# A change to a kernel

A Trainium2 kernel in raw Bass. Each change is traced through the code before it is run; then its result is given, and at the end why.

## The inputs

From the reference program:

~~~python
kernel_name = 'mk_gnn_resnorm_d4_gnn_r8_aa80c3'
~~~

The reference program's inputs, by name, type and shape:

~~~text
x: float32 [256, 768]
src: int32 [4352]
dst: int32 [4352]
edge_type_3: int32 [4352]
edge_type_34: int32 [4352]
L0_gnn_query_embs: float32 [8, 64, 768]
L0_gnn_W_rel1: float32 [3, 768, 768]
L0_gnn_W_root1: float32 [768, 768]
L0_gnn_b1: float32 [768]
L0_gnn_W_rel2: float32 [3, 768, 768]
L0_gnn_W_root2: float32 [768, 768]
L0_gnn_b2: float32 [768]
L0_gnn_Wg: float32 [768, 1536]
L0_gnn_bg: float32 [768]
L0_gnn_Wq: float32 [768, 1536]
L0_gnn_bq: float32 [768]
L1_gnn_W: float32 [768, 768]
L1_gnn_b: float32 [768]
L2_gnn_W1: float32 [3, 768, 768]
L2_gnn_q1: float32 [768, 4]
L2_gnn_k1: float32 [768, 4]
L2_gnn_b1: float32 [768]
L2_gnn_W2: float32 [3, 768, 768]
L2_gnn_q2: float32 [768, 1]
L2_gnn_k2: float32 [768, 1]
L2_gnn_b2: float32 [768]
L3_gnn_W_rel: float32 [34, 768, 768]
L3_gnn_W_root: float32 [768, 768]
L3_gnn_b_rgcn: float32 [768]
L3_gnn_W_gcn: float32 [768, 768]
L3_gnn_b_gcn: float32 [768]
~~~

## The kernel

This version passes the check below. Parts that the changes do not touch are left out, as marked.

~~~python
from contextlib import ExitStack
from itertools import product
import concourse.bass as bass
from concourse import mybir
P = 128
F32 = mybir.dt.float32
F32R = mybir.dt.float32r
BF16 = mybir.dt.bfloat16
I32 = mybir.dt.int32
ALU = mybir.AluOpType
ACT = mybir.ActivationFunctionType
AX = mybir.AxisListType
NODES, FEAT, EDGES = 256, 768, 4352
NT = NODES // P
KC = FEAT // P
EC = EDGES // P
HALF = FEAT // 2
# ... lines 18 to 25 left out
def on_pool(n):
    return n % 4 == 2
def in_psum(n):
    return n % 2 == 1
def at_banks(n):
    return 2 * ((n + 2) % 3)
def by_dve(n):
    return n - (n + 1) // 4
def by_pool(n):
    return (n + 1) // 4
R3, R34 = 3, 34
HEADS1 = 4
SLOPE, MASKED = 0.2, 1e30
CAP = 2 * P
THIRD = FEAT // 3
# ... lines 41 to 44 left out
def build(nc, A):
    with ExitStack() as ctx:
        def sb(name, shape, dt=F32):
            return ctx.enter_context(nc.sbuf_tensor(name, shape, dt))
        def sem(name):
            return ctx.enter_context(nc.semaphore(name))
        PS = ctx.enter_context(nc.psum_tensor("PS", [P, 8, 512], F32))
        at_w = (nc.sbuf_base + 63) // 64 * 64
        W = [sb(f"W{i}", [P, KC, FEAT]) for i in range(2)]
        WR = [nc.alloc_sbuf_tensor_at(f"WR{i}", [P, KC, FEAT], F32R, offset=at_w + i * KC * FEAT * 4) for i in range(2)]
        xN, xT = sb("xN", [P, NT, FEAT]), sb("xT", [P, KC, NODES])
        xTR = nc.alloc_sbuf_tensor_at("xTR", [P, KC, NODES], F32R, offset=at_w + (2 * KC + NT) * FEAT * 4)
        at_h = (nc.sbuf_base + 63) // 64 * 64
        hN, hT = sb("hN", [P, NT, FEAT]), sb("hT", [P, KC, NODES])
        biasN = sb("biasN", [P, 6, FEAT])
        S1 = nc.alloc_sbuf_tensor_at("S1", [P, EC, NODES], BF16, offset=at_h)
        SMALL = 16 * 6
        WH = [nc.alloc_sbuf_tensor_at(f"WH{i}", [P, KC, 2, P], F32R, offset=at_h + 1024 * (12 + 6 * i)) for i in range(3)]
        AI = sb("AI", [P, NT, NODES])
        base = (nc.sbuf_base + 63) // 64 * 64
        ctx.enter_context(nc.sbuf_tensor("stretch", [P, 111 * 256], F32))
        def put(name, shape, dt, at):
            return nc.alloc_sbuf_tensor_at(name, shape, dt, offset=base + int(at * 1024))
# ... lines 68 to 72 left out
        ident, ones = sb("ident", [P, P]), sb("ones", [P, P])
        iota1, iotab = sb("iota1", [P, NODES]), sb("iotab", [P, NODES], BF16)
        relid = sb("relid", [P, R34])
        keys = sb("keys", [P, 4, EC], I32)
        keyf = sb("keyf", [P, 4, EC])
        ekey = sb("ekey", [P, 2, EC])
        biasT = sb("biasT", [P, 3, KC])
        qk1 = sb("qk1", [P, KC, 2 * HEADS1])
        qkN = sb("qkN", [P, NT, R3, 2 * HEADS1])
        RC = sb("RC", [P, 2, NODES])
        stats, mv = sb("stats", [P, NT, 2, 6]), sb("mv", [P, NT, 2])
# ... lines 84 to 89 stand in the diff
            v = t[:, at:at + n]
            return v if dt == F32 else v.bitcast(dt)
        QH = [put(f"QH{h}", [P, UNITS, GATE_B, THIRD], F32R, 24 + 24 * h) for h in range(2)]
        SIGS, SIGP = (view(arena, 7936 + 1024 * i, 1024) for i in range(2))
# ... lines 94 to 97 left out
        alphaT = hqT = xT[:]
        qiN = hN
# ... lines 100 to 114 left out
        QKB = view(arena, 4608, 2 * FEAT)
        QKC = QKB.rearrange("p (f c) -> p c f", c=2)
        SEEN = [view(arena, 6144 + FEAT * i, FEAT) for i in range(4)]
        SC = [view(arena, 9216 + 768 * i, 768) for i in range(2)]
# ... lines 119 to 139 left out
        OT = [put(f"OT{j}", [P, 2, P], BF16, 107 + 0.5 * j) for j in range(2)]
# ... lines 141 to 151 left out
        bad, flag = sb("bad", [P, 2]), sb("flag", [P, 1], I32)
        rcs, rcm = sb("rcs", [P, 2, 2]), sb("rcm", [P, 2])
# ... lines 154 to 164 left out
        w_used = sem("w_used")
# ... lines 166 to 171 left out
        ai_ready, deg_summed, dinv_sd, dinv_ready = sem("ai_ready"), sem("deg_summed"), sem("dinv_sd"), sem("dinv_ready")
# ... lines 173 to 180 left out
        aq_summed = sem("aq_summed")
        relu_bias_in, xs1_hi, xs1_ready = sem("relu_bias_in"), sem("xs1_hi"), sem("xs1_ready")
        wr_hi, wr_ready, wr_used = sem("wr_hi"), sem("wr_ready"), sem("wr_used")
# ... lines 184 to 190 stand in the diff
        hs_hi, hs_ready, mt_hi = sem("hs_hi"), sem("hs_ready"), sem("mt_hi")
        wt_hi, wt_ready, wt_used, ts_ready = sem("wt_hi"), sem("wt_ready"), sem("wt_used"), sem("ts_ready")
        xr_copied, xr_turned, xrT_copied = sem("xr_copied"), sem("xr_turned"), sem("xrT_copied")
# ... lines 194 to 201 left out
        enc_done, h1_copied, rel_done = sem("enc_done"), sem("h1_copied"), sem("rel_done")
# ... lines 203 to 213 left out
        gate_w = [WgT[0:FEAT], WqT[0:FEAT], WqT[FEAT:]]
        stream = [WgT[FEAT:], A["W_root1"]] + [A["W_rel1"][r] for r in range(R3)] + gate_w
        stream += [A["W_root2"]] + [A["W_rel2"][r] for r in range(R3)] + gate_w
        stream += [A["L1_W"]] + [A["W1"][r] for r in range(R3)] + [A["W2"][r] for r in range(R3)] + [A["L3_root"]]
        FIRST34 = len(stream)
# ... lines 219 to 221 left out
        def _(sp):
# ... lines 223 to 227 left out
            for m, w in enumerate(stream):
# ... lines 229 to 245 left out
                elif m in (3, 4, 5, 6):
                    sp.wait_ge(wr_used, 3 * (m - 2))
                    sp.sem_inc(w_used, 1)
                else:
                    sp.wait_ge(w_used, m - 1)
                if m == 0:
                    for q in range(3):
                        cols = slice(q * THIRD, (q + 1) * THIRD)
                        sp.dma_start(W[0][:, :, cols], turned(w)[:, :, cols]).then_inc(w_in[0] if q == 2 else first_in[q], 16)
                else:
                    sp.dma_start(W[m % 2][:], turned(w)).then_inc(w_in[m % 2], 16)
            for n in range(2 * R34):
                r, q = divmod(n, 2)
                if n < 4:
                    if q == 0:
                        sp.wait_ge(w_used, FIRST34 - 1 + r)
# ... lines 262 to 264 left out
                sp.dma_start(W[(FIRST34 + r) % 2][:, :, cols], turned(A["L3_rel"][r])[:, :, cols]).then_inc(rel_w_in[r % 2][q], 16)
            m = FIRST34 + R34
            sp.wait_ge(w_lo, 2 * R34 - 2)
            sp.dma_start(W[m % 2][:], turned(A["L3_gcn"])).then_inc(w_in[m % 2], 16)
            for t in range(NT):
                sp.wait_ge(ln_done, 2 * 3 + t + 1)
                sp.dma_start(A["out"][t * P:(t + 1) * P, :], xN[:, t, :]).then_inc(out_done, 16)
            sp.wait_ge(out_done, 16 * NT)
        @block.gpsimd
        def _(pool):
            steps = [0]
            def then(ins):
                steps[0] += 1
                ins.then_inc(pool_step, 1)
                pool.wait_ge(pool_step, steps[0])
# ... lines 280 to 282 left out
            pool.dma_start(biasN[:, 5, :], A["bg"].partition_broadcast(P)).then_inc(bg_in, 16)
# ... lines 284 to 300 left out
            pool.dma_start(xN[:], A["x"].rearrange("(t p) f -> p t f", p=P)).then_inc(x_in, 16)
            pool.dma_start(xT[:], turned(A["xT"])).then_inc(x_in, 16)
            def third_lo_first(w):
                part = third_turned(WR[(1 + w // 3) % 2], w % 3)
                pool.wait_ge(wr_hi, w + 1)
                nc.gpsimd.tensor_tensor(part, third_turned(W[(1 + w // 3) % 2], w % 3), WH[(w + 1) % 3][:].bitcast(F32),
                                        ALU.subtract).then_inc(wr_ready, 1)
# ... lines 308 to 322 left out
            for i, n in enumerate(("b_gcn", "L1_b", "L2_b1", "L2_b2", "b_rgcn")):
                pool.dma_start(biasN[:, i, :], A[n].partition_broadcast(P)).then_inc(small_in, 16)
            for g in range(2):
                pool.wait_ge(hg_ready, GATE_B * (g + 1))
                pool.dma_start(QH[1][64:P], QH[0][64:P]).then_inc(hg_copied, 16)
                for c in range(2, STEPS, 4):
# ... lines 329 to 334 left out
                    nc.gpsimd.tensor_tensor(PRDP[k % 2], SIGP, QD[h], ALU.mult).then_inc(pool_prod, 1)
# ... lines 336 to 341 left out
        def _(pe):
            def weights(m):
                pe.wait_ge(w_in[m % 2], 16 * (m // 2 + 1))
            def keep_busy(count, bank):
                for _ in range(count):
                    pe.matmul(PS[:, bank, 0:NODES], iotab[:, 0:P], iotab[:], start=True, stop=True)
            def natural(bank, T, Wm, first=True, last=True, ready=None, tile_sem=None):
                for t in range(NT):
                    if t and tile_sem:
                        mm.then_inc(tile_sem, 1)
                    for h in range(2):
                        for k in range(KC):
                            if ready and t == h == 0 and k % 2 == 0:
                                ready(k // 2)
                            mm = pe.matmul(PS[:, bank + 2 * t + h, 0:HALF], T[:, k, t * P:(t + 1) * P],
                                           Wm[:, k, h * HALF:(h + 1) * HALF],
                                           start=first and k == 0, stop=last and k == KC - 1, skip_group_check=not first)
                return mm
            def turned_product(bank, T, Wm, first=True, last=True, between=None, ready=None, bank_sem=None):
# ... lines 361 to 433 left out
            def to_turned(bank, N, ready=None):
                for t in range(NT):
                    if ready:
                        ready(t)
                    for k in range(KC):
                        mm = pe.transpose(PS[:, bank + k // 2, (k % 2) * NODES + t * P:(k % 2) * NODES + (t + 1) * P],
                                          N[:, t, k * P:(k + 1) * P], ident[:])
                return mm
# ... lines 442 to 467 left out
            natural3(qT[1], W[0], bank=3, last=True, tiles=[1]).then_inc(w_used, 1)
            pe.wait_ge(qg_ready, 4)
            def first_product(p):
                turn = 0
                T = (TS[0], xTR if p == 0 else TS[1])
# ... lines 473 to 513 left out
            for g in range(2):
# ... lines 515 to 556 left out
                if g:
                    pe.wait_ge(w_used, m0 + 4)
# ... lines 559 to 561 left out
                natural3(hT, W[(m0 + 4) % 2], bank=3, first=True, last=True,
                         ready=lambda j: pe.wait_ge(relu_done, 3 * g + j + 1)).then_inc(w_used, 1)
# ... lines 564 to 602 left out
                turned_product(0, hT, W[(m0 + 5) % 2], between=first_sums, bank_sem=hq_done).then_inc(w_used, 1)
# ... lines 604 to 621 left out
                Wq2 = W[(m0 + 6) % 2]
                def alpha_part(m, ks):
                    for k in ks:
                        mm = pe.matmul(PS[:, m // 2, (m % 2) * NODES:(m % 2 + 1) * NODES], Wq2[:, k, m * P:(m + 1) * P], qiT[:, k, :],
                                       start=k == 0 and m % 2 == 0, stop=k == KC - 1 and m % 2 == 1, skip_group_check=True)
# ... lines 627 to 642 left out
                alpha_part(5, range(KC)).then_inc(w_used, 1)
                pe.wait_ge(gate_part, 3 * g + 2)
                turn_part(1).then_inc(part_turned, 1)
                if g == 1:
                    keep_busy(18, 3)
                    pe.wait_ge(gate_part, 6)
                    turn_part(2).then_inc(part_turned, 1)
# ... lines 650 to 658 stand in the diff
                    at = t * R3 * NT + c
                    mm = pe.transpose(PS[:, at // 4, (at % 4) * P:(at % 4 + 1) * P], CNT[:, c // NT, c % NT, t * P:(t + 1) * P], ident[:])
# ... lines 661 to 681 stand in the diff
                    if j >= 2:
                        pe.wait_ge(xrT_copied, dve_turned(j - 2))
                    for kk in range(2):
# ... lines 685 to 699 left out
            def rows(n, bank, after_second=None):
                for q in range(3):
# ... lines 702 to 705 left out
                    for t in range(NT):
                        at = 3 * t + q
                        for i, (k, (a, b)) in enumerate(product(range(KC), ((0, 0), (1, 0), (0, 1)))):
                            if n % R3 == 0 and at == 0 and i % 6 == 0:
                                pe.wait_ge(ts_ready, n + k // 2 + 1)
                            mm = pe.matmul(PS[:, bank + at // 2, (at % 2) * THIRD:(at % 2 + 1) * THIRD],
                                           TS[a][:, k, t * P:(t + 1) * P], WT[b][w % 2][:, k, :],
                                           start=i == 0 and at in (0, 3, 4), stop=i == 3 * KC - 1 and q == 2, skip_group_check=True)
# ... lines 714 to 718 left out
            to_turned(0, xN, ready=lambda t: pe.wait_ge(ln_done, 2 + t + 1)).then_inc(x_turned, 1)
            u0 = 0
            for l, H in enumerate((HEADS1, 1)):
# ... lines 722 to 778 left out
                if l == 0:
# ... lines 780 to 786 left out
                    mm.then_inc(h_turned, 1)
            keep_busy(18, 7)
            to_turned(0, xN, ready=lambda t: pe.wait_ge(ln_done, 2 * 2 + t + 1)).then_inc(x_turned, 1)
            m = FIRST34 - 1
            weights(m)
            natural(0, xT, W[m % 2], ready=x_ready(2)).then_inc(w_used, 1)
# ... lines 793 to 837 left out
            def scatter(w, last=False):
# ... lines 839 to 843 left out
                for t in range(NT):
                    for part in range(2):
                        mm = pe.matmul(PS[:, 2 * t + q, 0:HALF], CT[j][:, t * P:(t + 1) * P],
                                       YS[part][s % 2][:], start=False, stop=w >= 2 * R34 - 2 and part == 1,
                                       skip_group_check=True)
# ... lines 849 to 872 left out
            with pe.Else():
# ... lines 874 to 876 left out
                def relation(r, j, nxt=True, last=False):
# ... lines 878 to 880 left out
                    aggregate(r + 2 * R3, xN, N34[j])
# ... lines 882 to 886 left out
                    mm = natural(0, MT[j], W[(FIRST34 + j) % 2], first=False, last=last)
# ... lines 888 to 892 left out
                    for j in range(2):
                        relation(i * 2 + j, j)
                relation(R34 - 2, 0)
# ... lines 896 to 911 stand in the diff
                return PS[:, bank:bank + 3, :].rearrange("p b (k n) -> p (b k) n", k=2)
            def counts_copy(n, cnt, bank=4):
                act.wait_ge(cnt_summed, n + 1)
                nc.scalar.copy(cnt, PS[:, bank, :].rearrange("p (s n) -> p s n", s=NT)).then_inc(cnt_copied, 1)
            def mt_copy(n, buf):
                for j in range(3):
                    act.wait_ge(agg_done, n * 3 + (j + 1))
                    nc.scalar.copy(MT[buf][:, 2 * j:2 * j + 2, :], PS[:, 6 + j % 2, :].rearrange("p (k n) -> p k n", k=2)
                                   ).then_inc(mt_copied, 1)
            def third_hi_first(w):
# ... lines 922 to 926 left out
                nc.scalar.copy(WH[(w + 1) % 3][:], third_turned(W[m % 2], w % 3)).then_inc(wr_hi, 1)
# ... lines 928 to 930 left out
            for t in range(NT):
                act.wait_ge(q_done if t == 0 else w_used, 1)
                if t == 0:
                    act.wait_ge(x_in, 32)
                    nc.scalar.copy(TS[0][:], xT[:]).then_inc(xs1_hi, 1)
                for j, h in product(range(2), range(2)):
                    nc.scalar.copy(query_rows(0, t, j, h), query_sums(t, j, h)).then_inc(qg_hi, 1)
# ... lines 938 to 941 left out
            def third_hi_turned(w):
# ... lines 943 to 947 left out
                nc.scalar.copy(WL[0][w % 2][:], third_turned(W[m % 2], w % 3)).then_inc(wl_hi, 1)
            for g in range(2):
# ... lines 950 to 961 left out
                for r in range(R3 if g == 0 else 0):
                    third_hi_first(3 * r + 3)
                    third_hi_first(3 * r + 4)
                    if r == R3 - 1:
                        act.wait_ge(deg_summed, 1)
                        nc.scalar.activation(dinv[:], PS[:, 5, 0:NT], ACT.Sqrt).then_inc(dinv_sd, 1)
# ... lines 968 to 975 left out
                for j in range(3):
# ... lines 977 to 980 left out
                    for m in (2 * j, 2 * j + 1):
                        ins = nc.scalar.activation(hT[:, m, :], PS[:, j, (m % 2) * NODES:(m % 2 + 1) * NODES], ACT.Relu,
                                                   bias=biasT[:, g, m:m + 1])
                    ins.then_inc(relu_done, 1)
                act.wait_ge(w_used, 7 * g + 6)
                for b in range(GATE_B):
                    nc.scalar.copy(node_rows(0, b), tiles3(3)[32 * b:32 * b + 32]).then_inc(hg_hi, 1)
                def hq_copy(j):
                    nc.scalar.copy(hqT[:, 2 * j:2 * j + 2, :], PS[:, j, :].rearrange("p (k n) -> p k n", k=2)).then_inc(hq_copied, 1)
# ... lines 990 to 992 left out
                for c in range(STEPS):
                    if c == 2:
                        act.wait_ge(w_used, 7 * g + 7)
# ... lines 996 to 1016 left out
                for j in range(3):
                    act.wait_ge(aq_summed, 3 * g + j + 1)
                    for m in (2 * j, 2 * j + 1):
                        ins = nc.scalar.activation(alphaT[:, m, :], hqT[:, m, :], ACT.Sigmoid, bias=biasT[:, 2, m:m + 1])
                    ins.then_inc(alpha_done, 1)
                    if g == 0:
                        act.wait_ge(gate_part, j + 1)
                        nc.scalar.copy(TS[0][:, 2 * j:2 * j + 2, :], hT[:, 2 * j:2 * j + 2, :]).then_inc(hs_hi, 1)
            def norm_x(n):
# ... lines 1026 to 1048 stand in the diff
                if q == 0:
                    act.wait_ge(w_in[m % 2], 16 * (m // 2 + 1))
# ... lines 1051 to 1061 stand in the diff
                                   ).then_inc(ts_hi, 1)
            turned_hi(0)
            u0 = 0
            for l, H in enumerate((HEADS1, 1)):
                def rows_out(r):
                    act.wait_ge(wt_used, 3 * (l * R3 + r + 1))
                    nc.scalar.copy(XR[:, r].rearrange("p t f -> p (t f)"),
                                   PS[:, 3 * (r % 2):3 * (r % 2) + 3, :].rearrange("p b n -> p (b n)")).then_inc(xr_copied, 1)
                for r in range(R3):
                    for w in range(9 * l + 3 * r, 9 * l + 3 * r + 3):
# ... lines 1072 to 1075 left out
                        if w == 8:
                            act.wait_ge(xr_turned, 8)
                            nc.scalar.copy(XT[:, 2, 2:4, :], PS[:, 7, :].rearrange("p (k n) -> p k n", k=2)).then_inc(xrT_act, 1)
# ... lines 1079 to 1088 left out
                def scores(u):
# ... lines 1090 to 1093 left out
                    for r in range(R3):
                        ins = nc.scalar.activation(SC[u % 2][:, r * NODES:(r + 1) * NODES],
                                                   PS[:, 4 - h % 2 * 2 + r // 2, (r % 2) * NODES:(r % 2 + 1) * NODES], ACT.Identity,
                                                   bias=qkN[:, t, r, h:h + 1])
                    ins.then_inc(score_done, 1)
# ... lines 1099 to 1103 left out
                for u in range(u0, u0 + 2 * H):
# ... lines 1105 to 1109 left out
                    nc.scalar.activation(EX[u % 2], SC[u % 2], ACT.Exp, bias=nmax[:, u % 8:u % 8 + 1], scale=-1.0).then_inc(exp_done, 1)
# ... lines 1111 to 1114 left out
                if l == 0:
                    for t in range(NT):
                        act.wait_ge(elu_min, t + 1)
                        nc.scalar.activation(xT[:, 3 * t:3 * t + 3, :], MT[0][:, 3 * t:3 * t + 3, :], ACT.Exp).then_inc(elu_exp, 1)
                    act.wait_ge(h_turned, 1)
# ... lines 1120 to 1122 left out
            def weight_hi(w):
# ... lines 1124 to 1129 left out
                nc.scalar.copy(WS[0][w % 3][:], W[(FIRST34 + r) % 2][:, :, q * HALF:(q + 1) * HALF]).then_inc(w_hi, 1)
            def counts_hi(p):
# ... lines 1132 to 1134 left out
                nc.scalar.copy(BB[:], PS[:, 7, :]).then_inc(bb_ready, 1)
# ... lines 1136 to 1152 left out
            with act.If(overflow < 1):
                nc.scalar.copy(XS[0][:], xN[:]).then_inc(xs_hi, 1)
# ... lines 1155 to 1173 left out
            with act.Else():
# ... lines 1175 to 1180 left out
                    mt_copy(r + 2 * R3, j)
                with act.Fori(0, LOOP34) as i:
                    for j in range(2):
# ... lines 1184 to 1193 stand in the diff
            steps = [0]
            def then(ins):
                steps[0] += 1
                ins.then_inc(dve_step, 1)
                dve.wait_ge(dve_step, steps[0])
            V = nc.vector
            def onehot(out, key):
                for c in range(EC):
                    ins = V.tensor_scalar(out[:, c, :], iotab[:], key[:, c:c + 1], None, ALU.is_equal)
                return ins
# ... lines 1204 to 1206 left out
            then(V.tensor_scalar(keyf[:, 0:2, :], keyf[:, 0:2, :], 1.0, None, ALU.add))
            dve.wait_ge(consts, 1)
            then(V.scalar_tensor_tensor(out=ekey[:, 0, :], in0=keyf[:, 2, :], scalar=1.5, in1=keyf[:, 1, :], op0=ALU.is_lt, op1=ALU.mult))
            then(V.tensor_scalar(ekey[:, 1, :], keyf[:, 2, :], STEP - 1.0, 1.0, ALU.mult, ALU.add))
            for c in range(EC):
                V.tensor_scalar(S1[:, c, :], iotab[:], keyf[:, 0, c:c + 1], None, ALU.is_equal)
                V.tensor_scalar(E[1][:, c, :], iotab[:], ekey[:, 0, c:c + 1], ekey[:, 1, c:c + 1], ALU.is_equal, ALU.mult
                                ).then_inc(chunk_ready, 1)
            dve.wait_ge(chunk_ready, EC)
            for h in range(2):
# ... lines 1217 to 1219 left out
                then(V.tensor_scalar(NRM[:, 0], both, STEP / 4, 1.0 / STEP, ALU.subtract, ALU.mult))
                then(V.tensor_scalar(high, NRM[:, 0], ROUND, ROUND, ALU.add, ALU.subtract))
                then(V.scalar_tensor_tensor(out=low, in0=high, scalar=-STEP, in1=both, op0=ALU.mult, op1=ALU.add))
            V.tensor_tensor(CNT[:, 0], CNT[:, 0], NRM[:, 1], ALU.add).then_inc(cnt_copied, 1)
            V.tensor_tensor(CNT[:, 1], CNT[:, 1], NRM[:, 2], ALU.add).then_inc(cnt_copied, 1)
# ... lines 1225 to 1233 left out
            def query_lo(t):
                for j, h in product(range(2), range(2)):
                    dve.wait_ge(qg_hi, 4 * t + 2 * j + h + 1)
                    V.tensor_tensor(query_rows(1, t, j, h), query_sums(t, j, h), query_rows(0, t, j, h).bitcast(F32),
                                    ALU.subtract).then_inc(qg_ready, 1)
            def sums_lo_first(r):
                for j in range(3):
                    dve.wait_ge(mt_hi, 3 * r + j + 1)
                    V.tensor_tensor(TS[1][:, 2 * j:2 * j + 2, :], PS[:, 6 + j % 2, :].rearrange("p (k n) -> p k n", k=2),
                                    TS[0][:, 2 * j:2 * j + 2, :].bitcast(F32), ALU.subtract).then_inc(mt_copied, 1)
# ... lines 1244 to 1247 left out
            V.tensor_tensor(xTR[:], xT[:], TS[0][:].bitcast(F32), ALU.subtract).then_inc(xs1_ready, 1)
# ... lines 1249 to 1255 left out
            V.tensor_tensor_scan(RUN, KEEP, OH.rearrange("p r c -> p (r c)"), 0.0, ALU.mult, ALU.add).then_inc(run_ready, 1)
# ... lines 1257 to 1260 left out
            for s in range(NT):
                ins = V.tensor_tensor(AI[:, s, s * P:(s + 1) * P], AI[:, s, s * P:(s + 1) * P], ident[:], ALU.add)
            ins.then_inc(ai_ready, 1)
# ... lines 1264 to 1286 left out
            V.scalar_tensor_tensor(out=bad[0:R34, 0:1], in0=bad[0:R34, 1:2], scalar=float(CAP), in1=bad[0:R34, 0:1],
                                   op0=ALU.is_gt, op1=ALU.add).then_inc(bad_ready, 1)
            dve.wait_ge(rel_in, 16)
            V.tensor_scalar(RELT[:], RELT[:], 1.0, pidx1[0:R34, 0:1], ALU.add, ALU.is_equal).then_inc(relt_ready, 1)
# ... lines 1291 to 1298 left out
            V.reciprocal(dinv[:], dinv[:]).then_inc(dinv_ready, 1)
            for c in range(EC):
                if c % 2 == 0:
                    dve.wait_ge(rows_looked, c // 2 + 1)
                V.tensor_tensor_reduce(E[1][:, c, :], PS[:, 3 + c // 2 % 3, (c % 2) * NODES:(c % 2 + 1) * NODES], E[1][:, c, :],
                                       1.0, 0.0, ALU.mult, ALU.add, t34f[:, 2, c:c + 1]).then_inc(slot_found, 1)
# ... lines 1305 to 1313 left out
            def third_lo_turned(w):
                dve.wait_ge(wl_hi, w + 1)
                V.tensor_tensor(WL[1][w % 2][:], third_turned(W[(8 + w // 3) % 2], w % 3), WL[0][w % 2][:].bitcast(F32),
                                ALU.subtract).then_inc(wl_ready, 1)
                if w % 3 == 2:
                    dve.wait_ge(wl_ready, w + 1)
                    dve.sem_inc(w_used, 1)
            for g in range(2):
                for b in range(GATE_B):
                    dve.wait_ge(hg_hi, GATE_B * g + b + 1)
                    V.tensor_tensor(node_rows(1, b), tiles3(3)[32 * b:32 * b + 32], node_rows(0, b).bitcast(F32),
                                    ALU.subtract).then_inc(hg_ready, 1)
# ... lines 1326 to 1333 left out
                for c in range(STEPS):
# ... lines 1335 to 1344 left out
                    V.tensor_tensor(PRD[k % 4], sig, QD[h], ALU.mult).then_inc(prod_done, 1)
# ... lines 1346 to 1359 left out
                for j in range(3):
# ... lines 1361 to 1363 left out
                    else:
                        dve.wait_ge(w_used, 7 * g + 8)
# ... lines 1366 to 1369 left out
                    V.tensor_tensor(hT[:, ks, :], hT[:, ks, :], tanhT[:, ks], ALU.add).then_inc(gate_part, 1)
                    if g == 0:
                        dve.wait_ge(hs_hi, j + 1)
                        V.tensor_tensor(TS[1][:, ks, :], hT[:, ks, :], TS[0][:, ks, :].bitcast(F32), ALU.subtract).then_inc(hs_ready, 1)
                rest = PS[:, 5, :].rearrange("p (t f) -> p t f", t=NT)
                if g == 0:
# ... lines 1376 to 1379 left out
                    V.tensor_copy(hN[:, :, 512:FEAT], rest).then_inc(hN_ready, 1)
                else:
                    dve.wait_ge(part_turned, 3)
                    for t in range(NT):
                        then(V.tensor_tensor(xN[:, t, 0:512], PS[:, 6 + t, :], xN[:, t, 0:512], ALU.add))
                        V.bn_stats(stats[:, t, 0, :], xN[:, t, 0:HALF])
                    dve.wait_ge(part_turned, 4)
                    then(V.tensor_tensor(xN[:, :, 512:FEAT], rest, xN[:, :, 512:FEAT], ALU.add))
                    for t in range(NT):
                        ins = V.bn_stats(stats[:, t, 1, :], xN[:, t, HALF:FEAT])
                    then(ins)
                if g == 0:
                    for p in range(R3 + 1):
# ... lines 1393 to 1395 left out
                        for j in range(3):
                            if p < R3:
                                dve.wait_ge(mt_hi, 3 * (R3 + p) + j + 1)
                                V.tensor_tensor(TS[1][:, 2 * j:2 * j + 2, :], PS[:, 6 + j % 2, :].rearrange("p (k n) -> p k n", k=2),
                                                TS[0][:, 2 * j:2 * j + 2, :].bitcast(F32), ALU.subtract).then_inc(mt_copied, 1)
                        if p < R3:
                            third_lo_turned(3 * p + 4)
            def row_stats(t):
                for h in range(2):
                    ins = V.bn_stats(stats[:, t, h, :], xN[:, t, h * HALF:(h + 1) * HALF])
                then(ins)
            def normalise(n):
                for t in range(NT):
                    ins = V.bn_aggr(mv[:, t, :], stats[:, t, :, :])
# ... lines 1410 to 1432 stand in the diff
                n, q = divmod(w, 3)
                dve.wait_ge(wt_hi, w + 1)
                V.tensor_tensor(WT[1][w % 2][:], W[n % 2][:, :, q * THIRD:(q + 1) * THIRD], WT[0][w % 2][:].bitcast(F32),
                                ALU.subtract).then_inc(wt_ready, 1)
                if q == 2:
                    dve.wait_ge(wt_ready, w + 1)
                    dve.sem_inc(w_used, 1)
            def rows_lo_turned(l):
                for i in range(3):
                    dve.wait_ge(ts_hi, 3 * l + i + 1)
                    V.tensor_tensor(TS[1][:, 2 * i:2 * i + 2, :], PS[:, 4 * l + i, :].rearrange("p (k n) -> p k n", k=2),
                                    TS[0][:, 2 * i:2 * i + 2, :].bitcast(F32), ALU.subtract).then_inc(ts_ready, 1)
# ... lines 1445 to 1448 left out
            V.tensor_scalar(NM, CN, 0.5, MASKED, ALU.is_lt, ALU.mult).then_inc(cn_ready, 1)
            dve.wait_ge(cn_ready, 1)
            u0 = 0
            for l, (H, bias) in enumerate(((HEADS1, 2), (1, 3))):
                if l == 1:
                    dve.wait_ge(qkb_in, 16)
                    then(V.tensor_scalar(QKB, QKB, -1.0, None, ALU.mult))
# ... lines 1456 to 1489 left out
                if l == 0:
                    dve.wait_ge(qk_done, 1)
                    V.tensor_scalar(qkN[:], PS[:, 3, 0:NT * R3 * 2 * H].rearrange("p (t r h) -> p t r h", t=NT, r=R3),
                                    -1.0, None, ALU.mult).then_inc(qkn_copied, 1)
# ... lines 1494 to 1500 left out
                def head_out(u):
# ... lines 1502 to 1504 left out
                    V.scalar_tensor_tensor(out=hN[:, t, cols], in0=PS[:, u % 2, 0:FEAT // H], scalar=zinv[:, u:u + 1],
                                           in1=biasN[:, bias, cols], op0=ALU.mult, op1=ALU.add).then_inc(evicted, 1)
                def elu(t):
                    flat = lambda a: a.rearrange("p a b -> p (a b)")
                    dve.wait_ge(evicted, 2 * H - 1 + t)
                    V.tensor_scalar(flat(MT[0][:, 3 * t:3 * t + 3, :]), hN[:, t, :], 0.0, None, ALU.min).then_inc(elu_min, 1)
                    then(V.tensor_scalar(hN[:, t, :], hN[:, t, :], 0.0, -1.0, ALU.max, ALU.add))
                    dve.wait_ge(elu_exp, t + 1)
                    V.tensor_tensor(hN[:, t, :], hN[:, t, :], flat(xT[:, 3 * t:3 * t + 3, :]), ALU.add).then_inc(att_done, 1)
                row_max(u0)
                for u in range(u0, u0 + 2 * H):
# ... lines 1516 to 1519 left out
                    V.tensor_tensor_reduce(EX[u % 2], EX[u % 2], CN[:, (u - u0) % NT, :], 1.0, 1e-16, ALU.mult, ALU.add,
# ... lines 1521 to 1530 left out
                else:
                    for t in range(NT):
                        for part in range(2):
                            dve.wait_ge(att_sum, u0 + 2 * t + part + 1)
                            xv = xN[:, t, part * HALF:(part + 1) * HALF]
                            then(V.scalar_tensor_tensor(out=xv, in0=PS[:, 2 * t + part, 0:HALF], scalar=zinv[:, t:t + 1], in1=xv,
                                                        op0=ALU.mult, op1=ALU.add))
                            ins = V.bn_stats(stats[:, t, part, :], xv)
# ... lines 1539 to 1546 stand in the diff
                r, q = divmod(w, 2)
                dve.wait_ge(w_hi, w + 1)
                V.tensor_tensor(WS[1][w % 3][:], W[(FIRST34 + r) % 2][:, :, q * HALF:(q + 1) * HALF], WS[0][w % 3][:].bitcast(F32),
                                ALU.subtract).then_inc(w_lo, 1)
            def pair_onehots(p, j):
                if p and j == 0:
                    dve.wait_ge(c_done, p)
                for e in range(2):
                    key = KS[:, 4 * p + 2 * j + e, :]
                    V.tensor_scalar(OS[j][:, e, :], iotab[:], key[:, 0:1], None, ALU.is_equal)
                    ins = V.tensor_scalar(OT[j][:, e, :], iotab[:, 0:P], key[:, 1:2], None, ALU.is_equal)
                if j == 1:
                    ins.then_inc(oh_ready, 1)
# ... lines 1560 to 1569 left out
            def sums_lo(p, i):
                dve.wait_ge(ms_hi, 3 * p + i + 1)
                V.tensor_tensor(MS[1][p % 2][:, 2 * i:2 * i + 2, :], PS[:, 6 + i % 2, :].rearrange("p (k n) -> p k n", k=2),
                                MS[0][p % 2][:, 2 * i:2 * i + 2, :].bitcast(F32), ALU.subtract).then_inc(ms_ready, 1)
            def rows_lo(w):
                p, s = divmod(w, 4)
                dve.wait_ge(y_hi, w + 1)
                V.scalar_tensor_tensor(out=YS[1][s % 2][:], in0=PS[:, 4 + s % 2, 0:HALF], scalar=rcs[:, p % 2, s // 2:s // 2 + 1],
                                       in1=YS[0][s % 2][:].bitcast(F32), op0=ALU.mult, op1=ALU.subtract).then_inc(y_ready, 1)
# ... lines 1579 to 1586 left out
            def normalise34(r, j):
# ... lines 1588 to 1593 left out
                V.tensor_tensor(N34[j], A34[j], RC[:, 1, :].unsqueeze(1).to_broadcast([P, NT, NODES]), ALU.mult).then_inc(nrm_ready, 1)
            dve.wait_ge(slots_in, 16)
            overflow = dve.value_load(flag[0:1, 0:1])
            with dve.If(overflow < 1):
# ... lines 1598 to 1600 left out
                V.tensor_tensor(XS[1][:], xN[:], XS[0][:].bitcast(F32), ALU.subtract).then_inc(xs_ready, 1)
# ... lines 1602 to 1626 left out
            with dve.Else():
# ... lines 1628 to 1630 left out
                    for j in range(2):
                        onehot34(i * 2 + (j + 1), bass.ds(i * 2 + (j + 1), 1), j)
                        normalise34(i * 2 + j, j)
                onehot34(R34 - 1, slice(R34 - 1, R34), 0)
# ... lines 1635 to 1645 stand in the diff
    "x": ("x", None), "xT": ("x", "T"), "qU": ("L0_gnn_query_embs", "units"), "qT": ("L0_gnn_query_embs", "rowsT"),
    "src": ("src", None), "dst": ("dst", None), "t3": ("edge_type_3", None), "t34": ("edge_type_34", None),
    "W_rel1": ("L0_gnn_W_rel1", None), "W_root1": ("L0_gnn_W_root1", None), "b1": ("L0_gnn_b1", None),
# ... lines 1649 to 1680 left out
~~~

## The check

Each version is built for the chip and then run in the instruction-level simulator with its race detector on. The run must end, and the outputs must be finite and agree with the reference within bounds. A version can fail by a data race, a semaphore race, a deadlock, NaN or inf, wrong values, a read of memory that it has not written, or a refusal by the build. The simulator fills memory that was never written with NaN and refuses most reads of bytes that still belong to an earlier tile.

## Change 1, to the kernel above

~~~diff
--- before.py
+++ after.py
@@ -84,6 +84,8 @@
         sd, rstd = sb("sd", [P, NT]), sb("rstd", [P, NT])
         eps = sb("eps", [P, 1])
         dinv = sb("dinv", [P, NT])
+        scaled_rstd = sb("scaled_rstd", [P, NT])
+        BR = nc.alloc_sbuf_tensor_at("BR", [P, NT, FEAT], F32, offset=at_w + (2 * KC + NT) * FEAT * 4)
         nmax, first_exp = sb("nmax", [P, 8]), sb("first_exp", [P, 1])
         zsum, zinv = sb("zsum", [P, 8]), sb("zinv", [P, 8])
         def view(t, at, n, dt=F32):
@@ -184,7 +186,8 @@
         hq_done, hq_copied, aq_done = sem("hq_done"), sem("hq_copied"), sem("aq_done")
         h_turned, hN_ready = sem("h_turned"), sem("hN_ready")
         var_ready, sd_ready, ln_done, x_turned, xT_ready = (sem(n) for n in ("var_ready", "sd_ready", "ln_done", "x_turned", "xT_ready"))
-        gcn_scaled, gcn_sum = sem("gcn_scaled"), sem("gcn_sum")
+        gcn_scaled, gcn_sum, gcn_act, gcn_dve = sem("gcn_scaled"), sem("gcn_sum"), sem("gcn_act"), sem("gcn_dve")
+        bias_scaled = sem("bias_scaled")
         cn_turned, cn_copied, cn_ready = sem("cn_turned"), sem("cn_copied"), sem("cn_ready")
         rows_done, xT_dve, hT_act, hT_dve, evicted = (sem(n) for n in ("rows_done", "xT_dve", "hT_act", "hT_dve", "evicted"))
         wl_hi, wl_ready, wl_used = sem("wl_hi"), sem("wl_ready"), sem("wl_used")
@@ -650,9 +653,9 @@
             def x_ready(n):
                 def ready(j):
                     if j == 1:
-                        pe.wait_ge(xT_dve, n)
+                        pe.wait_ge(xT_dve, n - 1)
                     else:
-                        pe.wait_ge(xT_ready, 2 * n - 1 + j // 2)
+                        pe.wait_ge(xT_ready, 2 * n - 3 + j // 2)
                 return ready
             for t in range(NT):
                 for c in range(R3 * NT):
@@ -661,21 +664,26 @@
             mm.then_inc(cn_turned, 1)
             keep_busy(28, 3)
             pe.wait_ge(cn_copied, 1)
-            to_turned(0, xN, ready=lambda t: pe.wait_ge(ln_done, t + 1)).then_inc(x_turned, 1)
+            def gcn_sums(n):
+                for s in range(NT):
+                    pe.wait_ge(gcn_scaled, 2 * n - 1 + s)
+                    for k in range(KC):
+                        mm = pe.matmul(PS[:, k // 2, (k % 2) * NODES:(k % 2 + 1) * NODES], hN[:, s, k * P:(k + 1) * P], AI[:, s, :],
+                                       start=s == 0 and k % 2 == 0, stop=s == NT - 1 and k % 2 == 1, skip_group_check=True)
+                        if s == NT - 1 and k % 2:
+                            mm.then_inc(gcn_sum, 1)
+            def sums_ready(n):
+                def ready(j):
+                    if j == 1:
+                        pe.wait_ge(gcn_dve, n)
+                    else:
+                        pe.wait_ge(gcn_act, 2 * n - 1 + j // 2)
+                return ready
+            gcn_sums(1)
             m = 15
             weights(m)
-            natural(4, xT, W[m % 2], ready=x_ready(1), tile_sem=rows_done).then_inc(w_used, 1)
-            def gcn_aggregate(n):
-                for s in range(NT):
-                    pe.wait_ge(gcn_scaled, 2 * n - 1 + s)
-                    for t in range(NT):
-                        for h in range(2):
-                            mm = pe.matmul(PS[:, 2 * t + h, 0:HALF], AI[:, s, t * P:(t + 1) * P],
-                                           hN[:, s, h * HALF:(h + 1) * HALF], start=s == 0, stop=s == NT - 1)
-                        if s == NT - 1:
-                            mm.then_inc(gcn_sum, 1)
-            gcn_aggregate(1)
-            keep_busy(26, 7)
+            natural(4, hT, W[m % 2], ready=sums_ready(1), tile_sem=rows_done).then_inc(w_used, 1)
+            keep_busy(26, 3)
             def turn_rows(r):
                 pe.wait_ge(xr_copied, r + 1)
                 for j in range(3 * r, 3 * r + 3):
@@ -896,16 +904,10 @@
                 relation(R34 - 1, 1, nxt=False, last=True)
                 pe.wait_ge(rel_done, R34 + 2)
                 pe.sem_inc(enc_done, 1)
-            to_turned(4, hN, ready=lambda t: pe.wait_ge(h1_copied, t + 1)).then_inc(h_turned, 1)
-            def h_ready(j):
-                if j == 1:
-                    pe.wait_ge(hT_dve, 1)
-                else:
-                    pe.wait_ge(hT_act, j // 2 + 1)
+            gcn_sums(2)
             m = FIRST34 + R34
             pe.wait_ge(w_in[m % 2], 16 * (FIRST34 // 2 + 1))
-            natural(4, hT, W[m % 2], ready=h_ready, tile_sem=rows_done).then_inc(w_used, 1)
-            gcn_aggregate(2)
+            natural(4, hT, W[m % 2], ready=sums_ready(2), tile_sem=rows_done).then_inc(w_used, 1)
         @block.scalar
         def _(act):
             def turned_out(bank):
@@ -1026,23 +1028,17 @@
                 act.wait_ge(var_ready, n)
                 nc.scalar.activation(sd[:], mv[:, :, 1], ACT.Sqrt, bias=eps[:, 0:1]).then_inc(sd_ready, 1)
             def turn_x(n):
-                act.wait_ge(x_turned, n)
+                act.wait_ge(x_turned, n - 1)
                 for j in (0, 2):
                     nc.scalar.copy(xT[:, 2 * j:2 * j + 2, :], PS[:, j, :].rearrange("p (k n) -> p k n", k=2)).then_inc(xT_ready, 1)
-            def scale_rows(n):
-                for t in range(NT):
-                    if t == 0:
-                        act.wait_ge(rows_done, n)
-                        if n == 1:
-                            act.wait_ge(dinv_ready, 1)
-                    else:
-                        act.wait_ge(w_used, 16 if n == 1 else FIRST34 + 1)
-                    nc.scalar.activation(hN[:, t, :].rearrange("p (h f) -> p h f", h=2), PS[:, 4 + 2 * t:6 + 2 * t, 0:HALF],
-                                         ACT.Copy, scale=dinv[:, t:t + 1]).then_inc(gcn_scaled, 1)
+            def sums_out(n):
+                for j in (0, 2):
+                    act.wait_ge(gcn_sum, 3 * n - 2 + j)
+                    nc.scalar.copy(hT[:, 2 * j:2 * j + 2, :], PS[:, j, :].rearrange("p (k n) -> p k n", k=2)).then_inc(gcn_act, 1)
             act.wait_ge(cn_turned, 1)
             nc.scalar.copy(CN.rearrange("p t c -> p (t c)"), PS[:, 0:3, :].rearrange("p b n -> p (b n)")).then_inc(cn_copied, 1)
             norm_x(1)
-            turn_x(1)
+            sums_out(1)
             def third_hi(w):
                 n, q = divmod(w, 3)
                 m = 16 + n
@@ -1051,11 +1047,10 @@
                 if w >= 2:
                     act.wait_ge(wt_used, w - 1)
                 nc.scalar.copy(WT[0][w % 2][:], W[m % 2][:, :, q * THIRD:(q + 1) * THIRD]).then_inc(wt_hi, 1)
-            scale_rows(1)
             third_hi(0)
             third_hi(1)
             norm_x(2)
-            act.wait_ge(x_turned, 2)
+            act.wait_ge(x_turned, 1)
             def turned_hi(bank):
                 for i in range(3):
                     nc.scalar.copy(TS[0][:, 2 * i:2 * i + 2, :], PS[:, bank + i, :].rearrange("p (k n) -> p k n", k=2)
@@ -1184,10 +1179,7 @@
                         relation(i * 2 + j, j)
                 relation(R34 - 2, 0)
                 relation(R34 - 1, 1, nxt=False)
-            act.wait_ge(h_turned, 2)
-            for j in (0, 2):
-                nc.scalar.copy(hT[:, 2 * j:2 * j + 2, :], PS[:, 4 + j, :].rearrange("p (k n) -> p k n", k=2)).then_inc(hT_act, 1)
-            scale_rows(2)
+            sums_out(2)
             norm_x(4)
         @block.vector
         def _(dve):
@@ -1410,23 +1402,34 @@
                 ins.then_inc(var_ready, 1)
                 dve.wait_ge(sd_ready, n)
                 then(V.reciprocal(rstd[:], sd[:]))
+                if n == 1:
+                    dve.wait_ge(dinv_ready, 1)
+                    then(V.tensor_tensor(scaled_rstd[:], rstd[:], dinv[:], ALU.mult))
+                    for t in range(NT):
+                        V.tensor_scalar(hN[:, t, :], xN[:, t, :], mv[:, t, 0:1], scaled_rstd[:, t:t + 1], ALU.subtract, ALU.mult
+                                        ).then_inc(gcn_scaled, 1)
                 for t in range(NT):
                     V.tensor_scalar(xN[:, t, :], xN[:, t, :], mv[:, t, 0:1], rstd[:, t:t + 1], ALU.subtract, ALU.mult).then_inc(ln_done, 1)
                 dve.wait_ge(ln_done, 2 * n)
+            def middle_sums(n):
+                dve.wait_ge(gcn_sum, 3 * n - 1)
+                V.tensor_copy(hT[:, 2:4, :], PS[:, 1, :].rearrange("p (k n) -> p k n", k=2)).then_inc(gcn_dve, 1)
             def gcn_out(n, bias):
                 then(V.tensor_tensor(xN[:], xN[:], biasN[:, bias, :].unsqueeze(1).to_broadcast([P, NT, FEAT]), ALU.add))
                 for t in range(NT):
-                    dve.wait_ge(gcn_sum, 2 * n - 1 + t)
+                    if t == 0:
+                        dve.wait_ge(rows_done, n)
+                    else:
+                        dve.wait_ge(w_used, 16 if n == 1 else FIRST34 + 1)
                     xv = xN[:, t, :].rearrange("p (h f) -> p h f", h=2)
-                    then(V.scalar_tensor_tensor(out=xv, in0=PS[:, 2 * t:2 * t + 2, 0:HALF], scalar=dinv[:, t:t + 1], in1=xv,
+                    then(V.scalar_tensor_tensor(out=xv, in0=PS[:, 4 + 2 * t:6 + 2 * t, 0:HALF], scalar=dinv[:, t:t + 1], in1=xv,
                                                 op0=ALU.mult, op1=ALU.add))
                     row_stats(t)
             def middle_copy(n):
                 V.tensor_copy(xT[:, 2:4, :], PS[:, 1, :].rearrange("p (k n) -> p k n", k=2)).then_inc(xT_dve, 1)
             dve.wait_ge(small_in, SMALL)
             normalise(1)
-            dve.wait_ge(x_turned, 1)
-            middle_copy(1)
+            middle_sums(1)
             gcn_out(1, 1)
             normalise(2)
             def third_lo(w):
@@ -1539,8 +1542,11 @@
                     then(ins)
                 u0 += 2 * H
             normalise(3)
-            dve.wait_ge(x_turned, 3)
-            middle_copy(2)
+            dve.wait_ge(x_turned, 2)
+            middle_copy(1)
+            for t in range(NT):
+                ins = V.tensor_scalar(BR[:, t, :], biasN[:, 4, :], dinv[:, t:t + 1], None, ALU.mult)
+            ins.then_inc(bias_scaled, 1)
             def weight_lo(w):
                 if w >= 2 * R34:
                     return
@@ -1635,11 +1641,12 @@
                 normalise34(R34 - 2, 0)
                 normalise34(R34 - 1, 1)
             dve.wait_ge(enc_done, 1)
+            dve.wait_ge(bias_scaled, 1)
             for t in range(NT):
-                V.tensor_tensor(hN[:, t, :].rearrange("p (h f) -> p h f", h=2), PS[:, 2 * t:2 * t + 2, 0:HALF],
-                                biasN[:, 4, :].rearrange("p (h f) -> p h f", h=2), ALU.add).then_inc(h1_copied, 1)
-            dve.wait_ge(h_turned, 2)
-            V.tensor_copy(hT[:, 2:4, :], PS[:, 5, :].rearrange("p (k n) -> p k n", k=2)).then_inc(hT_dve, 1)
+                V.scalar_tensor_tensor(out=hN[:, t, :].rearrange("p (h f) -> p h f", h=2), in0=PS[:, 2 * t:2 * t + 2, 0:HALF],
+                                       scalar=dinv[:, t:t + 1], in1=BR[:, t, :].rearrange("p (h f) -> p h f", h=2),
+                                       op0=ALU.mult, op1=ALU.add).then_inc(gcn_scaled, 1)
+            middle_sums(2)
             gcn_out(2, 0)
             normalise(4)
 _IN = {
~~~

### Trace

1. The diff, hunk by hunk.
 - Allocations: `scaled_rstd` [P,2], and `BR` [P,NT,FEAT] F32 placed at `at_w + (2 * KC + NT) * FEAT * 4`.
 - Semaphores: `gcn_act`, `gcn_dve`, `bias_scaled` are new.
 - PE `x_ready`: thresholds on `xT_dve`, `xT_ready` lowered.
 - PE first GCN: `to_turned` plus `gcn_aggregate` replaced by `gcn_sums(1)` into banks 0-2 and `natural(4, hT, ...)` into banks 4-7; `keep_busy` moves from bank 7 to bank 3.
 - PE tail: `gcn_sums(2)`, then `natural(4, hT, ...)`.
 - ACT: `turn_x` threshold n-1; `scale_rows` replaced by `sums_out`; the `x_turned` wait goes from 2 to 1; the `h_turned` wait at the tail is removed.
 - DVE: `normalise(1)` also writes scaled `hN`; `middle_sums`; `gcn_out` reads banks 4-7; `BR` is written after `middle_copy(1)`; the tail writes scaled `hN` from banks 0-3 with `BR`.

2. Counts of `x_turned`. The first `to_turned(0, xN)` is gone, so the remaining ones make 1 (awaiting `ln_done` 3, 4) and 2 (awaiting `ln_done` 5, 6). ACT waits 1 before `turned_hi(0)`; DVE waits 2 before `middle_copy(1)`. That `middle_copy` is now the first, so `xT_dve` reaches 1, and `x_ready(2)` waits for `n - 1` = 1. For `xT_ready` it waits 2*2-3+0 = 1 and 2, matching one `turn_x` of two copies. The call of `turn_x` itself is in left-out lines; the old thresholds 3 and 4 match a single later call after the first. The counts agree.

3. First GCN, operands. DVE's `normalise(1)` awaits `dinv_ready` 1, an increment by its own earlier `V.reciprocal`, then `scaled_rstd` goes through `then`, which waits. `hN` tile 0 raises `gcn_scaled` to 1, tile 1 to 2. `gcn_sums(1)` waits 1 for s=0 and 2 for s=1. Does the xN normalisation overwrite xN before hN has read it? Both are on DVE, and the in-place `xN[:, t, :]` write follows its read by another instruction; the Trainium skill's VectorE page says the next op does not start until the pipe empties, and the stale reads it reports are read-after-write. That likely closes.

4. First GCN, banks. `cn_copied` 1 is awaited before banks 0-2 are overwritten, so the CN copy is done. With `start=s == 0 and k % 2 == 0`, each bank is cleared once, at k=0, 2, 4; k=1, 3, 5 find clear bits and overwrite; s=1 accumulates. `gcn_sum` rises at k=1, 3, 5 of s=1, so 1, 2, 3. ACT waits 3*1-2+0 = 1 and 3; DVE waits 2. ACT copies banks 0 and 2, DVE copies bank 1: no shared bank. `natural(4, hT, ...)` waits `gcn_act` 1, `gcn_dve` 1, `gcn_act` 2 at k=0, 2, 4. Sound.

5. First GCN, output. `natural` increments `rows_done` at the last matmul of t=0, whose banks are 4-5; `gcn_out` waits 1, then reads `PS[:, 4:6]`. For t=1 it waits `w_used` 16 and reads banks 6-7. Could the busy matmuls collide? They now go to bank 3, outside banks 4-7. The next write of banks 0-2 is after `ln_done` 3, later than all of this. Closed. The left-out `w_used` increments are not altered by the diff.

6. Where does `BR` lie? W[0] and W[1] take 2*KC*FEAT floats and xN NT*FEAT, so the offset is the one after xN. `xTR` is put at exactly the same offset as the alias of `xT`. `xT` holds KC*NODES = 6*256 = 1536 floats per partition; `BR` holds 2*768 = 1536. `BR` therefore covers all of `xT`: `BR[:, 0]` is chunks 0-2, `BR[:, 1]` chunks 3-5.

7. Who uses `xT` when `BR` is written? On DVE: `dve.wait_ge(x_turned, 2)`, `middle_copy(1)`, then at once `V.tensor_scalar(BR[:, t, :], ...)` for t=0, 1. No wait lies between. At that moment PE is at `natural(0, xT, W[m % 2], ready=x_ready(2))`, which reads xT chunk 2 only after `xT_dve` 1, the very increment that precedes the BR writes. ACT's `turn_x` copies write chunks 0-1 and 4-5 upon the same `x_turned` 2.

8. Does any line order PE's reads before the BR writes? The one that tells of their end is `natural(...).then_inc(w_used, 1)`, and DVE does not await it before `BR`. `natural` for t=0 and t=1 makes 24 matmuls over `xT`, beginning after `xT_dve`; two DVE writes of 768 elements each have no edge to them. The ACT copies likewise have no edge to DVE. So it is a write against reads (PE) and a write against writes (ACT) of the same SBUF bytes. The DVE queue order of `middle_copy` and `BR` gives no order with the other engines. The suspicion stands.

9. Tail, for completeness. DVE's scaled hN for t=0 reads banks 0-1 and raises `gcn_scaled` to 3; t=1 reads banks 2-3 and raises it to 4. `gcn_sums(2)` waits 2*2-1+0 = 3 for s=0 and then runs all k: k=4 and 5 write bank 2. DVE's t=1 read of `PS[:, 2:4, 0:HALF]` may be under way, since 3 tells only of t=0. The old code transposed into banks 4-6 here. So bank 2 is a second unordered pair, and the PSUM page of the Trainium skill says that two engines in one bank and quadrant collide and are not arbitrated.

10. Tail counts. `gcn_sum` becomes 4, 5, 6; ACT waits 4 and 6, DVE 5; `gcn_act` waits are 3 and 4, `gcn_dve` 2; `rows_done` 2; `w_used` FIRST34+1 as before. No cycle appears. `bias_scaled` has one increment and one wait.

11. Weighing. The counts and operands hold, so no deadlock or refusal shows. Met first is the aliasing of `BR` over live `xT`, unordered on every schedule; it could also spoil values, but the detector names the unordered accesses. The bank 2 overlap in the tail is of the same kind. The forecast is a data race.

Verdict before the run: it fails with a data race (chance of passing: 3 in 100).

### Result

The version failed with a data race.

~~~text
RaceCondition: Single-core race (core 0)
WRITE(BR_62) without proper synchronization with prior op WRITE(xT) which is DVE instruction #678, but this WRITE is only synchronized with DVE instructions through #677.
Prior Instruction I-11116 : DVE TensorCopy wait:S[x_turned]>=2 out=[dt.float32@xT_set+512:[[1536, 128], [1, 512]]] in=[dt.float32@PS_set+512:[[4096, 128], [1, 512]]]  update:S[xT_dve]++1
Current Instruction I-11117 : DVE TensorScalarPtr out=[dt.float32@BR_62_set:[[1536, 128], [1, 768]]] in=[dt.float32@biasN_set+3072:[[4608, 128], [1, 768]], dt.float32@dinv_set:[[2, 128], [1, 1]]] op0=AluOpType.mult reverse0=False op1=AluOpType.bypass reverse1=False apply_transpose=False is_tensor_scalar_addr=False is_scalar_tensor_tensor=False is_tensor_tensor_scan=False negate_second_output=False 
~~~

## Trying a fix

Steps 6 to 8 found `BR` over live `xT`; the message shows its DVE pair: #678 writes floats 512 to 1023, `BR_62` 0 to 767, synchronised through #677. A wait for `w_used` FIRST34 covers DVE, PE and ACT. Step 9's bank 2 overlap is mended too.

~~~diff
--- before.py
+++ after.py
@@ -667,5 +667,5 @@
             def gcn_sums(n):
                 for s in range(NT):
-                    pe.wait_ge(gcn_scaled, 2 * n - 1 + s)
+                    pe.wait_ge(gcn_scaled, s + 1 if n == 1 else 4)
                     for k in range(KC):
                         mm = pe.matmul(PS[:, k // 2, (k % 2) * NODES:(k % 2 + 1) * NODES], hN[:, s, k * P:(k + 1) * P], AI[:, s, :],
@@ -1545,4 +1545,5 @@
             dve.wait_ge(x_turned, 2)
             middle_copy(1)
+            dve.wait_ge(w_used, FIRST34)
             for t in range(NT):
                 ins = V.tensor_scalar(BR[:, t, :], biasN[:, 4, :], dinv[:, t:t + 1], None, ALU.mult)
~~~

The stream has 23 entries, so `natural` over `xT` likely raises `w_used` to FIRST34 = 23; it awaited `xT_dve` and both `xT_ready` counts, so all `xT` accesses precede `BR`. In the tail, count 4 tells of both DVE reads of banks 0-3. Neither wait depends on later work of its own engine. The risk left is a use of `xT` in left-out lines after `BR` is written, which seems unlikely. Chance of passing: 85 in 100.

The patched version passed the check.

The run confirms the patch as a whole, though not on a chip; neither hunk was tested alone. It cures the fault and keeps the change. It gives up overlap: DVE now waits for the whole `natural` over `xT`, and PE holds the tail sums of banks 0-1 too, where a wait for 4 ahead of `k` = 4 would do. FIRST34 is 23 by the printed lists; that `natural` over `xT` brings `w_used` to that count, and that nothing uses `xT` after `BR` is written, rest partly on left-out lines.

## Why change 1 failed

The message's rule: overlapping writes by two DVE instructions need synchronisation, even though both are on one engine. Before the change no `BR` write followed `middle_copy`, and the tail transposed into banks 4-6 while DVE read 0-3. Writing bank 2 needs both tiles' counts.

A chip could be harmed: PE can read bias values as `xT`; the Trainium skill's architecture page leaves engines unordered without semaphores. For the DVE pair alone, the run shows only that the detector found no order between the two writes.

The trace in hindsight. The trace's forecast was right. Steps 6 to 8 decided it: equal offsets and no wait before `BR`. They named PE and ACT as the other parties; the message names DVE's own copy, a pair the trace left untested.

Step 3 is false as a general rule in "the next op does not start until the pipe empties": the VectorE page adds that an op that is not held starts earlier. The pair that the step closed, a read of `xN` and a later write in the same queue, raised no fault in the patched run.

Step 2 rested on the left-out call of `turn_x`.

Step 8 is false in "beginning after `xT_dve`": the first two of the 24 matmuls, on chunks 0 and 1, wait for `xT_ready` 1 but not for `xT_dve`, and `xT_dve` 1 is awaited at chunk 2. The missing edge is the same.

Step 9's second fault is sound by the code (`gcn_scaled` 3 releases writes to bank 2 while DVE may read banks 2-3), but no run showed it, as the check stopped earlier. The patched version lacks it: the second `gcn_sums` waits for 4 before its first matmul.

To carry over. When a new buffer is placed by offset over an existing one, list every writer and reader of the old bytes, those on the writing engine itself included, and find what orders each one before the first new write that overlaps it, or after the last use of the new buffer on those bytes.
